# A change to a kernel

A Trainium2 kernel in raw Bass. Each change is traced through the code before it is run; then its result is given, and at the end why.

## The inputs

From the reference program:

~~~python
kernel_name = 'mk_dlrm_tower_d1_rec_r8_5889e6'
~~~

The reference program's inputs, by name, type and shape:

~~~text
dense_ctx: float32 [512, 16]
ids: int32 [512, 32]
tbl_0: float32 [1250, 64]
tbl_1: float32 [1250, 64]
tbl_2: float32 [12500, 64]
tbl_3: float32 [1250, 64]
tbl_4: float32 [12500, 64]
tbl_5: float32 [1250, 64]
tbl_6: float32 [12500, 64]
tbl_7: float32 [1250, 64]
tbl_8: float32 [1000, 64]
tbl_9: float32 [12500, 64]
tbl_10: float32 [125000, 64]
tbl_11: float32 [1250, 64]
tbl_12: float32 [1250, 64]
tbl_13: float32 [12500, 64]
tbl_14: float32 [12500, 64]
tbl_15: float32 [125000, 64]
tbl_16: float32 [1250, 64]
tbl_17: float32 [1000, 64]
tbl_18: float32 [1250, 64]
tbl_19: float32 [125000, 64]
tbl_20: float32 [1250, 64]
tbl_21: float32 [1000, 64]
tbl_22: float32 [1250, 64]
tbl_23: float32 [12500, 64]
tbl_24: float32 [1250, 64]
tbl_25: float32 [1250, 64]
tbl_26: float32 [1250, 64]
tbl_27: float32 [1250, 64]
tbl_28: float32 [1250, 64]
tbl_29: float32 [1250, 64]
tbl_30: float32 [1250, 64]
tbl_31: float32 [1250, 64]
W_top1: float32 [272, 512]
b_top1: float32 [512]
W_top2: float32 [512, 256]
b_top2: float32 [256]
W_top3: float32 [256, 1]
L0_rec_kernel: float32 [64, 496, 64]
L0_rec_W: float32 [256, 496]
L0_rec_b: float32 [256]
~~~

## The kernel

This version passes the check below.

~~~python
from contextlib import ExitStack
import concourse.bass as bass
from concourse import mybir
F32 = mybir.dt.float32
F32R = mybir.dt.float32r
U32 = mybir.dt.uint32
ALU = mybir.AluOpType
ACT = mybir.ActivationFunctionType
P = 128
BATCH = 512
FIELDS = 32
EMB = 64
D1 = 256
CTX = 16
H1, H2 = 512, 256
BT = BATCH // P
CHUNKS = FIELDS // 2
TILES = [(c, i) for c in range(CHUNKS) for i in range(2 * c + 1)]
NT = len(TILES)
GROUPS = NT // 2
COLS = 4
SLOTS = 16
WIN = COLS * SLOTS
WINS = NT // WIN
KS = 8
SLICES = NT // KS
K_RAW = 2
K_RING = 9
T_RING = 3
LEAD = 8
E_RING = 3
G_RING = 4
PROD_RING = 4
def pair_index(i, j):
    return i * FIELDS - i * (i + 1) // 2 + (j - i - 1)
def last_group(c):
    return ((c + 1) ** 2 - 1) // 2
def plan():
    steps, slices = [], 0
    fields = [("parts", 0, 0)] + [("turn", 0, u) for u in range(3)]
    for c in range(1, CHUNKS):
        fields += [("parts", c, 0)] + [("turn", c, u) for u in range(3)]
    done = 0
    for g in range(GROUPS):
        room = (2 * g - KS) // KS + K_RING
        while done < len(fields):
            kind, c, u = fields[done]
            at = c * c - (LEAD if kind == "parts" else LEAD - 2 - 2 * u)
            if c * c > 2 * g + 1 and at > 2 * g + 1:
                break
            if kind == "parts":
                while slices < min(SLICES, room, 2 + 3 * c):
                    steps.append(("split", slices, 0))
                    slices += 1
            steps.append(fields[done])
            done += 1
        while slices < SLICES and KS * slices <= 2 * g + 1 + KS:
            steps.append(("split", slices, 0))
            slices += 1
        steps.append(("group", g, 0))
        if g % 4 == 3 and slices < min(SLICES, room):
            steps.append(("split", slices, 0))
            slices += 1
    return steps
def build(nc, ids, tables, kern, w_pairs, b_int, dense_t, w1, b1, w2, b2, w3, ident, selector, out):
    steps = plan()
    with ExitStack() as ctx:
        def sb(name, shape, dt=F32):
            return ctx.enter_context(nc.sbuf_tensor(name, shape, dt))
        def sem(name):
            return ctx.enter_context(nc.semaphore(name))
        ids_sb = sb("ids_sb", [P, BT, FIELDS], U32)
        gathered = sb("gathered", [P, G_RING, BT, 2 * EMB])
        parts = sb("parts", [P, 2, BT, 2, 2 * EMB])
        x_split = sb("x_split", [P, FIELDS, BATCH], F32R)
        partner = sb("partner", [P, E_RING, BATCH])
        k_raw = sb("k_raw", [P, K_RAW, KS * P])
        k_hi = sb("k_hi", [P, K_RING, KS, P], F32R)
        k_lo = sb("k_lo", [P, K_RING, KS, P], F32R)
        prod = sb("prod", [P, PROD_RING, 2, BATCH])
        pair_sums = sb("pair_sums", [P, WINS, BATCH])
        ident_sb = sb("ident_sb", [P, P])
        sel_sb = sb("sel_sb", [P, 2 * 32 - 2])
        w_pairs_sb = sb("w_pairs_sb", [P, WINS, D1])
        w1c_sb = sb("w1c_sb", [CTX, H1])
        w1_sb = gathered[:, 0:2].rearrange("p r t n -> p (r t n)").rearrange("p (k n) -> p k n", n=H1)
        w2_sb = gathered[:, 2:4].rearrange("p r t n -> p (r t n)").rearrange("p (k n) -> p k n", n=H2)
        w3_sb = sb("w3_sb", [P, H2 // P])
        dense_sb = sb("dense_sb", [CTX, BATCH])
        b_int_sb = sb("b_int_sb", [P, D1 // P])
        b1_sb = sb("b1_sb", [P, H1 // P])
        b2_sb = sb("b2_sb", [P, H2 // P])
        y_sb = sb("y_sb", [1, BATCH])
        h1_sb = prod[:, 0:2].rearrange("p a b n -> p (a b) n")
        z_sb, h2_sb = prod[:, 2], prod[:, 3]
        t_ps = ctx.enter_context(nc.psum_tensor("t_ps", [P, T_RING, 2, BATCH], F32))
        tp_ps = ctx.enter_context(nc.psum_tensor("tp_ps", [P, BATCH], F32))
        sum_ps = ctx.enter_context(nc.psum_tensor("sum_ps", [P, BATCH], F32))
        ids_in = sem("ids_in")
        ident_in = sem("ident_in")
        top_in = sem("top_in")
        late_in = sem("late_in")
        raw_in = [sem(f"raw_in{r}") for r in range(K_RAW)]
        rows_in = [sem(f"rows_in{r}") for r in range(G_RING)]
        k_rounded = sem("k_rounded")
        k_ready = sem("k_ready")
        turned = sem("turned")
        high_ready = sem("high_ready")
        low_ready = sem("low_ready")
        turned_kept = sem("turned_kept")
        t_ready = sem("t_ready")
        prod_ready = sem("prod_ready")
        prod_used = sem("prod_used")
        window_kept = sem("window_kept")
        z_done = sem("z_done")
        z_kept = sem("z_kept")
        h1_done = sem("h1_done")
        h1_kept_a = sem("h1_kept_a")
        h1_kept_v = sem("h1_kept_v")
        h2_done = sem("h2_done")
        h2_kept_a = sem("h2_kept_a")
        h2_kept_v = sem("h2_kept_v")
        y_done = sem("y_done")
        y_kept = sem("y_kept")
        stored = sem("stored")
        block = ctx.enter_context(nc.Block())
        TOP = [(w_pairs_sb[:], w_pairs), (w1c_sb[:], w1[D1:D1 + CTX]),
               (w3_sb[:], w3), (dense_sb[:], dense_t), (b_int_sb[:], b_int), (b1_sb[:], b1), (b2_sb[:], b2)]
        n_top = 16 * len(TOP)
        @block.sync
        def _(sp):
            sp.dma_start(ids_sb[:], ids.bitcast(U32).rearrange("(t p) f -> p t f", p=P)).then_inc(ids_in, 16)
            sp.dma_start(ident_sb[:], ident).then_inc(ident_in, 16)
            sp.dma_start(sel_sb[:], selector).then_inc(ident_in, 16)
            for s in range(SLICES):
                if s >= K_RAW:
                    sp.wait_ge(k_ready, s - K_RAW + 1)
                for half in range(2):
                    sp.dma_start(k_raw[half * EMB:(half + 1) * EMB, s % K_RAW, :],
                                 kern[:, s * KS * P:(s + 1) * KS * P]).then_inc(raw_in[s % K_RAW], 16)
                if s == K_RAW:
                    for dst, src in TOP:
                        sp.dma_start(dst, src).then_inc(top_in, 16)
            sp.wait_ge(turned, 3 * CHUNKS)
            sp.dma_start(w1_sb, w1[0:D1].rearrange("(k p) n -> p k n", p=P)).then_inc(late_in, 16)
            sp.dma_start(w2_sb, w2.rearrange("(k p) n -> p k n", p=P)).then_inc(late_in, 16)
            sp.wait_ge(y_kept, 1)
            sp.dma_start(out.rearrange("b a -> a b"), y_sb[:]).then_inc(stored, 16)
            sp.wait_ge(stored, 16)
        @block.gpsimd
        def _(pool):
            pool.wait_ge(ids_in, 16)
            for c in range(CHUNKS):
                if c >= G_RING:
                    pool.wait_ge(turned, 3 * (c - G_RING) + 3)
                for f in range(2):
                    for t in range(BT):
                        pool.indirect_dma_start(
                            gathered[:, c % G_RING, t, f * EMB:(f + 1) * EMB], None, tables[2 * c + f],
                            bass.IndirectOffsetOnAxis(ap=ids_sb[:, t, 2 * c + f:2 * c + f + 1], axis=0),
                        ).then_inc(rows_in[c % G_RING], 16)
        @block.tensor
        def _(pe):
            def turn(c, u):
                if c == 0 and u == 0:
                    pe.wait_ge(ident_in, 32)
                if u == 0:
                    pe.wait_ge(low_ready, c + 1)
                if 3 * c + u >= 1:
                    pe.wait_ge(turned_kept, 3 * c + u)
                for t in range(BT):
                    rows = parts[:, c % 2, t, u] if u < 2 else gathered[:, c % G_RING, t]
                    mm = pe.transpose(tp_ps[:, t * P:(t + 1) * P], rows, ident_sb[:])
                mm.then_inc(turned, 1)
            def products(g):
                if g >= T_RING:
                    pe.wait_ge(prod_ready, g - T_RING + 1)
                for h in range(2):
                    t = 2 * g + h
                    c, i = TILES[t]
                    s, k = t // KS, t % KS
                    if t % KS == 0:
                        pe.wait_ge(k_ready, s + 1)
                    if i == 0 or (i == 1 and h == 0):
                        pe.wait_ge(turned_kept, 3 * c + 2)
                    pe.matmul(t_ps[:, g % T_RING, h, :], k_hi[:, s % K_RING, k, :], x_split[:, i, :], start=True, stop=False)
                    mm = pe.matmul(t_ps[:, g % T_RING, h, :], k_lo[:, s % K_RING, k, :], x_split[:, i, :],
                                   start=False, stop=True)
                mm.then_inc(t_ready, 1)
            def reduce(q):
                w, k = q // SLOTS, q % SLOTS
                pe.wait_ge(prod_ready, 2 * q + 2)
                if k == 0 and w >= 1:
                    pe.wait_ge(window_kept, w)
                for j in range(COLS):
                    t = COLS * q + j
                    mm = pe.matmul(sum_ps[32 * j:32 * j + 32, :], sel_sb[:, 30 - 2 * k:62 - 2 * k],
                                   prod[:, (t // 2) % PROD_RING, t % 2, :], start=(k == 0), stop=(k == SLOTS - 1),
                                   tile_position=(0, 32 * j))
                mm.then_inc(prod_used, 1)
            for kind, n, u in steps:
                if kind == "turn":
                    turn(n, u)
                if kind == "group":
                    products(n)
                    if n % 2 == 1 and n >= 3:
                        reduce((n - 3) // 2)
            reduce(GROUPS // 2 - 1)
            pe.wait_ge(top_in, n_top)
            pe.wait_ge(window_kept, WINS)
            for m in range(D1 // P):
                for w in range(WINS):
                    mm = pe.matmul(t_ps[:, 0, m, :], w_pairs_sb[:, w, m * P:(m + 1) * P], pair_sums[:, w, :],
                                   start=(w == 0), stop=(w == WINS - 1))
                mm.then_inc(z_done, 1)
            pe.wait_ge(late_in, 32)
            h1_ps = [t_ps[:, 1, 0, :], t_ps[:, 1, 1, :], t_ps[:, 2, 0, :], t_ps[:, 2, 1, :]]
            for n in range(H1 // P):
                pe.matmul(h1_ps[n], w1c_sb[:, n * P:(n + 1) * P], dense_sb[:], start=True, stop=False)
                for m in range(2):
                    if n == 0:
                        pe.wait_ge(z_kept, m + 1)
                    mm = pe.matmul(h1_ps[n], w1_sb[:, m, n * P:(n + 1) * P], z_sb[:, m, :], start=False, stop=(m == 1))
                mm.then_inc(h1_done, 1)
            h2_ps = [tp_ps[:], sum_ps[:]]
            for n in range(H2 // P):
                for m in range(H1 // P):
                    if n == 0:
                        pe.wait_ge(h1_kept_a if m % 2 == 0 else h1_kept_v, m // 2 + 1)
                    mm = pe.matmul(h2_ps[n], w2_sb[:, m, n * P:(n + 1) * P], h1_sb[:, m, :],
                                   start=(m == 0), stop=(m == H1 // P - 1))
                mm.then_inc(h2_done, 1)
            for m in range(H2 // P):
                pe.wait_ge(h2_kept_a if m == 0 else h2_kept_v, 1)
                mm = pe.matmul(t_ps[0:1, 0, 0, :], w3_sb[:, m:m + 1], h2_sb[:, m, :], start=(m == 0),
                               stop=(m == H2 // P - 1))
            mm.then_inc(y_done, 1)
        @block.scalar
        def _(act):
            def keep_window(w):
                act.wait_ge(prod_used, SLOTS * (w + 1))
                act.copy(pair_sums[:, w, :], sum_ps[:]).then_inc(window_kept, 1)
            for kind, n, u in steps:
                if kind == "split":
                    act.wait_ge(raw_in[n % K_RAW], 32 * (n // K_RAW + 1))
                    if n >= K_RING:
                        act.wait_ge(t_ready, (n - K_RING + 1) * KS // 2)
                    act.copy(k_hi[:, n % K_RING].rearrange("p k m -> p (k m)"), k_raw[:, n % K_RAW, :]).then_inc(k_rounded, 1)
                if kind == "parts":
                    act.wait_ge(rows_in[n % G_RING], 2 * BT * 16 * (n // G_RING + 1))
                    if n >= 2:
                        act.wait_ge(turned, 3 * (n - 2) + 2)
                    rows = gathered[:, n % G_RING].rearrange("p t (f e) -> p t f e", f=2)
                    act.copy(parts[:, n % 2, :, :, 0:EMB].bitcast(F32R), rows).then_inc(high_ready, 1)
                if kind == "turn":
                    act.wait_ge(turned, 3 * n + u + 1)
                    if u == 2 and n >= E_RING:
                        act.wait_ge(prod_ready, last_group(n - E_RING) + 1)
                    dst = x_split[:, 2 * n + u, :] if u < 2 else partner[:, n % E_RING, :]
                    act.copy(dst, tp_ps[:]).then_inc(turned_kept, 1)
                if kind == "group" and n % 2 == 1 and n >= 3 and (n - 3) // 2 % SLOTS == SLOTS - 1:
                    keep_window((n - 3) // 2 // SLOTS)
            keep_window(WINS - 1)
            act.wait_ge(top_in, n_top)
            for m in range(2):
                act.wait_ge(z_done, m + 1)
                act.activation(z_sb[:, m, :], t_ps[:, 0, m, :], ACT.Identity, bias=b_int_sb[:, m:m + 1]).then_inc(z_kept, 1)
            act.wait_ge(h1_done, 1)
            act.activation(h1_sb[:, 0, :], t_ps[:, 1, 0, :], ACT.Relu, bias=b1_sb[:, 0:1]).then_inc(h1_kept_a, 1)
            act.wait_ge(h1_done, 3)
            act.activation(h1_sb[:, 2, :], t_ps[:, 2, 0, :], ACT.Relu, bias=b1_sb[:, 2:3]).then_inc(h1_kept_a, 1)
            act.wait_ge(h2_done, 1)
            act.activation(h2_sb[:, 0, :], tp_ps[:], ACT.Relu, bias=b2_sb[:, 0:1]).then_inc(h2_kept_a, 1)
            act.wait_ge(y_done, 1)
            act.copy(y_sb[:], t_ps[0:1, 0, 0, :]).then_inc(y_kept, 1)
        @block.vector
        def _(dve):
            for kind, n, u in steps:
                if kind == "split":
                    dve.wait_ge(k_rounded, n + 1)
                    hi = k_hi[:, n % K_RING].rearrange("p k m -> p (k m)")
                    lo = k_lo[:, n % K_RING].rearrange("p k m -> p (k m)")
                    dve.tensor_tensor(lo, k_raw[:, n % K_RAW, :], hi.bitcast(F32), ALU.subtract).then_inc(k_ready, 1)
                if kind == "parts":
                    dve.wait_ge(high_ready, n + 1)
                    rows = gathered[:, n % G_RING].rearrange("p t (f e) -> p t f e", f=2)
                    dve.tensor_tensor(parts[:, n % 2, :, :, EMB:], rows, parts[:, n % 2, :, :, 0:EMB],
                                      ALU.subtract).then_inc(low_ready, 1)
                if kind == "group":
                    c0, c1 = TILES[2 * n][0], TILES[2 * n + 1][0]
                    dve.wait_ge(t_ready, n + 1)
                    if n >= PROD_RING:
                        dve.wait_ge(prod_used, (n - PROD_RING) // 2 + 1)
                    dve.wait_ge(turned_kept, 3 * c1 + 3)
                    a, b = c0 % E_RING, c1 % E_RING
                    q = partner[:, a:a + 1, :].broadcast_to([P, 2, BATCH])
                    if b == a + 1:
                        q = partner[:, a:b + 1, :]
                    if b < a:
                        q = partner[:, ::-(E_RING - 1), :]
                    dve.tensor_tensor(prod[:, n % PROD_RING], t_ps[:, n % T_RING], q, ALU.mult).then_inc(prod_ready, 1)
            dve.wait_ge(top_in, n_top)
            dve.wait_ge(h1_done, 2)
            dve.tensor_scalar(h1_sb[:, 1, :], t_ps[:, 1, 1, :], b1_sb[:, 1:2], 0.0, ALU.add, ALU.max).then_inc(h1_kept_v, 1)
            dve.wait_ge(h1_done, 4)
            dve.tensor_scalar(h1_sb[:, 3, :], t_ps[:, 2, 1, :], b1_sb[:, 3:4], 0.0, ALU.add, ALU.max).then_inc(h1_kept_v, 1)
            dve.wait_ge(h2_done, 2)
            dve.tensor_scalar(h2_sb[:, 1, :], sum_ps[:], b2_sb[:, 1:2], 0.0, ALU.add, ALU.max).then_inc(h2_kept_v, 1)
def kernel(**inputs):
    import numpy as np
    import concourse.bacc as bacc
    from concourse.bass_utils import run_bass_kernel_spmd
    kern = np.asarray(inputs["L0_rec_kernel"])
    w = np.asarray(inputs["L0_rec_W"])
    kern_tiles = np.zeros((EMB, NT, 2, EMB), kern.dtype)
    w_pairs = np.zeros((P, WINS, D1), w.dtype)
    for t, (c, i) in enumerate(TILES):
        for h in range(2):
            j = 2 * c + h
            if i < j:
                kern_tiles[:, t, h, :] = kern[:, pair_index(i, j), :].T
                q, k = t // COLS, t // COLS % SLOTS
                w_pairs[32 * (t % COLS) + 2 * k + h, q // SLOTS, :] = w[:, pair_index(i, j)]
    selector = np.zeros((P, 62), np.float32)
    selector[0:EMB, 30] = 1
    selector[EMB:P, 31] = 1
    arrays = {
        "ids": np.asarray(inputs["ids"]),
        **{f"tbl_{f}": np.asarray(inputs[f"tbl_{f}"]) for f in range(FIELDS)},
        "kern": kern_tiles.reshape(EMB, NT * P),
        "w_pairs": w_pairs,
        "b_int": np.asarray(inputs["L0_rec_b"]).reshape(-1, P).T,
        "dense_t": np.asarray(inputs["dense_ctx"]).T,
        "w1": np.asarray(inputs["W_top1"]),
        "b1": np.asarray(inputs["b_top1"]).reshape(-1, P).T,
        "w2": np.asarray(inputs["W_top2"]),
        "b2": np.asarray(inputs["b_top2"]).reshape(-1, P).T,
        "w3": np.asarray(inputs["W_top3"]).reshape(-1, P).T,
        "ident": np.eye(P, dtype=np.float32),
        "selector": selector,
    }
    nc = bacc.Bacc("TRN2", target_bir_lowering=False, num_devices=1)
    arrays = {f"in_{name}": np.ascontiguousarray(a) for name, a in arrays.items()}
    aps = {name[3:]: nc.dram_tensor(name, a.shape, mybir.dt.from_np(a.dtype), kind="ExternalInput").ap()
           for name, a in arrays.items()}
    tables = [aps.pop(f"tbl_{f}") for f in range(FIELDS)]
    out = nc.dram_tensor("out_y", (BATCH, 1), F32, kind="ExternalOutput").ap()
    build(nc, tables=tables, out=out, **aps)
    return run_bass_kernel_spmd(nc, [arrays], core_ids=[0]).results[0]["out_y"]
~~~

## The check

Each version is built for the chip and then run in the instruction-level simulator with its race detector on. The run must end, and the outputs must be finite and agree with the reference within bounds. A version can fail by a data race, a semaphore race, a deadlock, NaN or inf, wrong values, a read of memory that it has not written, or a refusal by the build. The simulator fills memory that was never written with NaN and refuses most reads of bytes that still belong to an earlier tile.

## Change 1, to the kernel above

~~~diff
--- before.py
+++ after.py
@@ -25,7 +25,8 @@
 KS = 8
 SLICES = NT // KS
 K_RAW = 2
-K_RING = 9
+K_RING = 10
+POOL_FROM = 12
 T_RING = 3
 LEAD = 8
 E_RING = 3
@@ -36,30 +37,21 @@
 def last_group(c):
     return ((c + 1) ** 2 - 1) // 2
 def plan():
-    steps, slices = [], 0
-    fields = [("parts", 0, 0)] + [("turn", 0, u) for u in range(3)]
-    for c in range(1, CHUNKS):
-        fields += [("parts", c, 0)] + [("turn", c, u) for u in range(3)]
-    done = 0
+    steps, slices, chunks = [], 0, 0
     for g in range(GROUPS):
         room = (2 * g - KS) // KS + K_RING
-        while done < len(fields):
-            kind, c, u = fields[done]
-            at = c * c - (LEAD if kind == "parts" else LEAD - 2 - 2 * u)
-            if c * c > 2 * g + 1 and at > 2 * g + 1:
-                break
-            if kind == "parts":
-                while slices < min(SLICES, room, 2 + 3 * c):
-                    steps.append(("split", slices, 0))
-                    slices += 1
-            steps.append(fields[done])
-            done += 1
+        while chunks < CHUNKS and chunks * chunks - min(LEAD, max(0, 2 * chunks - 2)) <= 2 * g + 1:
+            while slices < min(SLICES, room, 2 + 3 * chunks):
+                steps.append(("split", slices))
+                slices += 1
+            steps.append(("fields", chunks))
+            chunks += 1
         while slices < SLICES and KS * slices <= 2 * g + 1 + KS:
-            steps.append(("split", slices, 0))
+            steps.append(("split", slices))
             slices += 1
-        steps.append(("group", g, 0))
+        steps.append(("group", g))
         if g % 4 == 3 and slices < min(SLICES, room):
-            steps.append(("split", slices, 0))
+            steps.append(("split", slices))
             slices += 1
     return steps
 def build(nc, ids, tables, kern, w_pairs, b_int, dense_t, w1, b1, w2, b2, w3, ident, selector, out):
@@ -71,7 +63,6 @@
             return ctx.enter_context(nc.semaphore(name))
         ids_sb = sb("ids_sb", [P, BT, FIELDS], U32)
         gathered = sb("gathered", [P, G_RING, BT, 2 * EMB])
-        parts = sb("parts", [P, 2, BT, 2, 2 * EMB])
         x_split = sb("x_split", [P, FIELDS, BATCH], F32R)
         partner = sb("partner", [P, E_RING, BATCH])
         k_raw = sb("k_raw", [P, K_RAW, KS * P])
@@ -103,11 +94,17 @@
         raw_in = [sem(f"raw_in{r}") for r in range(K_RAW)]
         rows_in = [sem(f"rows_in{r}") for r in range(G_RING)]
         k_rounded = sem("k_rounded")
-        k_ready = sem("k_ready")
+        k_ready_v = sem("k_ready_v")
+        k_ready_p = sem("k_ready_p")
+        def wait_split(engine, s):
+            if s < POOL_FROM:
+                engine.wait_ge(k_ready_v, s + 1)
+            else:
+                engine.wait_ge(k_ready_p, s - POOL_FROM + 1)
         turned = sem("turned")
         high_ready = sem("high_ready")
         low_ready = sem("low_ready")
-        turned_kept = sem("turned_kept")
+        partner_ready = sem("partner_ready")
         t_ready = sem("t_ready")
         prod_ready = sem("prod_ready")
         prod_used = sem("prod_used")
@@ -134,14 +131,14 @@
             sp.dma_start(sel_sb[:], selector).then_inc(ident_in, 16)
             for s in range(SLICES):
                 if s >= K_RAW:
-                    sp.wait_ge(k_ready, s - K_RAW + 1)
+                    wait_split(sp, s - K_RAW)
                 for half in range(2):
                     sp.dma_start(k_raw[half * EMB:(half + 1) * EMB, s % K_RAW, :],
                                  kern[:, s * KS * P:(s + 1) * KS * P]).then_inc(raw_in[s % K_RAW], 16)
                 if s == K_RAW:
                     for dst, src in TOP:
                         sp.dma_start(dst, src).then_inc(top_in, 16)
-            sp.wait_ge(turned, 3 * CHUNKS)
+            sp.wait_ge(turned, CHUNKS)
             sp.dma_start(w1_sb, w1[0:D1].rearrange("(k p) n -> p k n", p=P)).then_inc(late_in, 16)
             sp.dma_start(w2_sb, w2.rearrange("(k p) n -> p k n", p=P)).then_inc(late_in, 16)
             sp.wait_ge(y_kept, 1)
@@ -150,27 +147,35 @@
         @block.gpsimd
         def _(pool):
             pool.wait_ge(ids_in, 16)
-            for c in range(CHUNKS):
+            def gather(c):
                 if c >= G_RING:
-                    pool.wait_ge(turned, 3 * (c - G_RING) + 3)
+                    pool.wait_ge(turned, c - G_RING + 1)
                 for f in range(2):
                     for t in range(BT):
                         pool.indirect_dma_start(
                             gathered[:, c % G_RING, t, f * EMB:(f + 1) * EMB], None, tables[2 * c + f],
                             bass.IndirectOffsetOnAxis(ap=ids_sb[:, t, 2 * c + f:2 * c + f + 1], axis=0),
                         ).then_inc(rows_in[c % G_RING], 16)
+            for c in range(G_RING - 1):
+                gather(c)
+            for kind, n in steps:
+                if kind == "fields" and n + G_RING - 1 < CHUNKS:
+                    gather(n + G_RING - 1)
+                if kind == "split" and n >= POOL_FROM:
+                    pool.wait_ge(k_rounded, n + 1)
+                    hi = k_hi[:, n % K_RING].rearrange("p k m -> p (k m)")
+                    lo = k_lo[:, n % K_RING].rearrange("p k m -> p (k m)")
+                    pool.tensor_tensor(lo, k_raw[:, n % K_RAW, :], hi.bitcast(F32), ALU.subtract).then_inc(k_ready_p, 1)
         @block.tensor
         def _(pe):
-            def turn(c, u):
-                if c == 0 and u == 0:
+            def turn(c):
+                if c == 0:
                     pe.wait_ge(ident_in, 32)
-                if u == 0:
-                    pe.wait_ge(low_ready, c + 1)
-                if 3 * c + u >= 1:
-                    pe.wait_ge(turned_kept, 3 * c + u)
+                pe.wait_ge(rows_in[c % G_RING], 2 * BT * 16 * (c // G_RING + 1))
+                if c >= 1:
+                    pe.wait_ge(high_ready, 2 * c)
                 for t in range(BT):
-                    rows = parts[:, c % 2, t, u] if u < 2 else gathered[:, c % G_RING, t]
-                    mm = pe.transpose(tp_ps[:, t * P:(t + 1) * P], rows, ident_sb[:])
+                    mm = pe.transpose(tp_ps[:, t * P:(t + 1) * P], gathered[:, c % G_RING, t], ident_sb[:])
                 mm.then_inc(turned, 1)
             def products(g):
                 if g >= T_RING:
@@ -180,9 +185,9 @@
                     c, i = TILES[t]
                     s, k = t // KS, t % KS
                     if t % KS == 0:
-                        pe.wait_ge(k_ready, s + 1)
+                        wait_split(pe, s)
                     if i == 0 or (i == 1 and h == 0):
-                        pe.wait_ge(turned_kept, 3 * c + 2)
+                        pe.wait_ge(low_ready, 2 * c + 2)
                     pe.matmul(t_ps[:, g % T_RING, h, :], k_hi[:, s % K_RING, k, :], x_split[:, i, :], start=True, stop=False)
                     mm = pe.matmul(t_ps[:, g % T_RING, h, :], k_lo[:, s % K_RING, k, :], x_split[:, i, :],
                                    start=False, stop=True)
@@ -198,9 +203,9 @@
                                    prod[:, (t // 2) % PROD_RING, t % 2, :], start=(k == 0), stop=(k == SLOTS - 1),
                                    tile_position=(0, 32 * j))
                 mm.then_inc(prod_used, 1)
-            for kind, n, u in steps:
-                if kind == "turn":
-                    turn(n, u)
+            for kind, n in steps:
+                if kind == "fields":
+                    turn(n)
                 if kind == "group":
                     products(n)
                     if n % 2 == 1 and n >= 3:
@@ -240,24 +245,20 @@
             def keep_window(w):
                 act.wait_ge(prod_used, SLOTS * (w + 1))
                 act.copy(pair_sums[:, w, :], sum_ps[:]).then_inc(window_kept, 1)
-            for kind, n, u in steps:
+            for kind, n in steps:
                 if kind == "split":
                     act.wait_ge(raw_in[n % K_RAW], 32 * (n // K_RAW + 1))
                     if n >= K_RING:
                         act.wait_ge(t_ready, (n - K_RING + 1) * KS // 2)
                     act.copy(k_hi[:, n % K_RING].rearrange("p k m -> p (k m)"), k_raw[:, n % K_RAW, :]).then_inc(k_rounded, 1)
-                if kind == "parts":
-                    act.wait_ge(rows_in[n % G_RING], 2 * BT * 16 * (n // G_RING + 1))
-                    if n >= 2:
-                        act.wait_ge(turned, 3 * (n - 2) + 2)
-                    rows = gathered[:, n % G_RING].rearrange("p t (f e) -> p t f e", f=2)
-                    act.copy(parts[:, n % 2, :, :, 0:EMB].bitcast(F32R), rows).then_inc(high_ready, 1)
-                if kind == "turn":
-                    act.wait_ge(turned, 3 * n + u + 1)
-                    if u == 2 and n >= E_RING:
+                if kind == "fields":
+                    act.wait_ge(turned, n + 1)
+                    if n >= E_RING:
                         act.wait_ge(prod_ready, last_group(n - E_RING) + 1)
-                    dst = x_split[:, 2 * n + u, :] if u < 2 else partner[:, n % E_RING, :]
-                    act.copy(dst, tp_ps[:]).then_inc(turned_kept, 1)
+                    act.copy(partner[:, n % E_RING, :], tp_ps[:]).then_inc(partner_ready, 1)
+                    for f in range(2):
+                        rows = slice(f * EMB, (f + 1) * EMB)
+                        act.copy(x_split[rows, 2 * n + f, :], tp_ps[rows, :]).then_inc(high_ready, 1)
                 if kind == "group" and n % 2 == 1 and n >= 3 and (n - 3) // 2 % SLOTS == SLOTS - 1:
                     keep_window((n - 3) // 2 // SLOTS)
             keep_window(WINS - 1)
@@ -275,23 +276,24 @@
             act.copy(y_sb[:], t_ps[0:1, 0, 0, :]).then_inc(y_kept, 1)
         @block.vector
         def _(dve):
-            for kind, n, u in steps:
-                if kind == "split":
+            for kind, n in steps:
+                if kind == "split" and n < POOL_FROM:
                     dve.wait_ge(k_rounded, n + 1)
                     hi = k_hi[:, n % K_RING].rearrange("p k m -> p (k m)")
                     lo = k_lo[:, n % K_RING].rearrange("p k m -> p (k m)")
-                    dve.tensor_tensor(lo, k_raw[:, n % K_RAW, :], hi.bitcast(F32), ALU.subtract).then_inc(k_ready, 1)
-                if kind == "parts":
-                    dve.wait_ge(high_ready, n + 1)
-                    rows = gathered[:, n % G_RING].rearrange("p t (f e) -> p t f e", f=2)
-                    dve.tensor_tensor(parts[:, n % 2, :, :, EMB:], rows, parts[:, n % 2, :, :, 0:EMB],
-                                      ALU.subtract).then_inc(low_ready, 1)
+                    dve.tensor_tensor(lo, k_raw[:, n % K_RAW, :], hi.bitcast(F32), ALU.subtract).then_inc(k_ready_v, 1)
+                if kind == "fields":
+                    for f in range(2):
+                        dve.wait_ge(high_ready, 2 * n + f + 1)
+                        rows, other = slice(f * EMB, (f + 1) * EMB), slice((1 - f) * EMB, (2 - f) * EMB)
+                        dve.tensor_tensor(x_split[other, 2 * n + f, :], partner[rows, n % E_RING, :],
+                                          x_split[rows, 2 * n + f, :].bitcast(F32), ALU.subtract).then_inc(low_ready, 1)
                 if kind == "group":
                     c0, c1 = TILES[2 * n][0], TILES[2 * n + 1][0]
                     dve.wait_ge(t_ready, n + 1)
                     if n >= PROD_RING:
                         dve.wait_ge(prod_used, (n - PROD_RING) // 2 + 1)
-                    dve.wait_ge(turned_kept, 3 * c1 + 3)
+                    dve.wait_ge(partner_ready, c1 + 1)
                     a, b = c0 % E_RING, c1 % E_RING
                     q = partner[:, a:a + 1, :].broadcast_to([P, 2, BATCH])
                     if b == a + 1:
~~~

### Trace

1. The diff, hunk by hunk.
 - Constants: `K_RING` goes from 9 to 10, and `POOL_FROM = 12` is added.
 - `plan()`: one `("fields", c)` step replaces one `parts` and three `turn` steps.
 - `parts` is removed.
 - Semaphores: `k_ready` is split into `k_ready_v`/`k_ready_p` behind `wait_split`, and `partner_ready` replaces `turned_kept`.
 - Sync: waits use `wait_split` and `turned >= CHUNKS`.
 - GpSimd: gathers follow `steps`, and it subtracts slices 12..31 into `k_lo`.
 - PE: `turn(c)` transposes `gathered` once into `tp_ps`; products wait on `low_ready`.
 - ACT: one `partner` copy and two half-partition `x_split` copies.
 - DVE: slices 0..11, plus two partition-shifted subtracts into `x_split`.

2. Space. `parts` took 2*4*2*128*4 = 8192 bytes per partition. One more ring entry in `k_hi` and `k_lo` takes 2*8*128*4 = 8192 bytes. The total is unchanged to the byte, and PSUM is untouched.

3. Plan. NT = 256, GROUPS = 128, SLICES = 32. Fields 0 and 1 come before group 0 (thresholds 0 and 1, both <= 1). Fields 2 has 4-2 = 2 and comes before group 1; fields 3 has 9-4 = 5 and comes before group 2; fields 15 has 217 and comes before group 108. Chunk c is first used at tile c*c, so every fields step precedes its group. The loop `KS * slices <= 2 * g + 1 + KS` forces slice 31 by g = 120, and its tiles start at group 124. All 16 chunks and 32 slices are emitted.

4. Can ACT wait on a group that comes later in the plan? Split s waits for `t_ready` 4(s-9). Emission under `room` gives s-9 <= (2g-8)//8, so the last group needed is at most g-5. The forced loop's condition admits only much smaller s. Fields n waits for `last_group(n - 3) + 1`: n=3 needs group 0 and sits before group 2; n=4 needs group 1 and sits before group 5; n=15 needs group (169-1)//2 = 84 and sits before 108. All are earlier steps.

5. GpSimd order. Gathers 0, 1, 2 come first with no wait on `turned`. At fields 0 it issues gather 3, also without that wait. At fields n it issues gather n+3, waiting for `turned >= n`, which is PE's turn n-1, an earlier step. PE's turn n needs rows issued at fields n-3. Could a Pool subtract hold up a gather in a cycle? The subtract waits for `k_rounded >= n+1`, from ACT's same step, whose own waits are earlier ones by step 4. No cycle arises.

6. The loop PE → ACT → PE. `turn(c)` waits for `high_ready >= 2c`, from ACT's fields c-1; ACT fields n waits for `turned >= n+1`, from PE's same step. DVE fields n waits for `high_ready` 2n+1 and 2n+2, from the same step. DVE group n waits for `t_ready` n+1 and `prod_used` (n-4)//2+1: for n=4 that is reduce(0), issued after products(3), needing `prod_ready` 2. `keep_window(0)` is at group 33, and reduce(16) follows at group 35. Every wait points to an earlier step or to another engine's part of the same step in an acyclic order.

7. Sync at slice s uses `wait_split(sp, s - K_RAW)`. s=13 waits for split 11, `k_ready_v >= 12`; s=14 waits for split 12, `k_ready_p >= 1`; s=31 waits for split 29, `k_ready_p >= 18`. DVE makes 12 increments and Pool 20. Each releasing subtract waited for the ACT copy through `k_rounded`, so both readers of the `k_raw` slot have finished. The handover closes on these numbers.

8. `k_lo` reuse across engines. Pool split 12 writes slot 2, last written by DVE for slice 2 and read by PE. ACT waits for `t_ready >= 12` before its copy, which is groups 0..11 and therefore tiles 0..23, slices 0..2. Pool waits for `k_rounded >= 13`, behind that copy. PE's first read of slice 12 waits for `k_ready_p >= 1`. All edges are present.

9. `gathered`: the former readers were ACT, DVE and PE; now only the transpose reads the gathered rows. PE waits for `rows_in` 128*(c//4+1), the full total of eight DMAs, and the next eight to that slot wait for `turned >= c+1`. No partial count from two rounds can meet a wait. The late weights load after `turned >= 16`, when all transposes have completed.

10. `tp_ps` is one bank. Turn c waits for `high_ready >= 2c`, the second half copy of chunk c-1. The Trainium skill's PSUM page calls the ScalarE queue strict FIFO, and the increment sits on the last engine instruction rather than a nop. The partner copy precedes it in that queue. DVE does not touch `tp_ps` until the tail; the h2 matmuls there follow `h1_kept_a`, behind all ACT reads of the bank.

11. `partner`: DVE reads slot n%3 in both subtracts and in groups of chunk n. Does `prod_ready` cover the new subtract reads? Fields n-3 precedes `last_group(n-3)` in the same in-order DVE queue, and ACT waits for that group's increment. It does. `partner_ready` is incremented once per chunk, so `c1 + 1` is the right count, and both halves of a straddling group are covered.

12. Values. After the transpose, rows 0..63 hold field 2n and rows 64..127 hold field 2n+1. For f=0 the high part goes to rows 0..63 and the low part to 64..127; for f=1 they swap. Does a swapped order spoil the contraction? Sync loads the same 64-row `kern` into both halves of `k_raw`, so `k_hi` and `k_lo` are identical in both halves and the sum is unchanged. The low part is `partner[rows] - x_split[rows]`, the same field in both operands.

13. `x_split` readiness. PE waits for `low_ready >= 2c+2` at the first tile of chunk c, for c=15 the value 32. DVE makes two increments per chunk, 32 in all. Each low subtract follows the matching high copy, so all 128 rows of fields 2c and 2c+1 are written. Tiles of chunk c use i <= 2c, so no unwritten field is read.

14. Legality. The DVE inputs are both in SBUF and both start at 0 (f=0) or 64 (f=1), the same quadrant, so the two-input hang condition is not met. The output starts at 64 or 0 with 64 partitions; the skill's vector page only describes a changed start quadrant as making an instruction held. Could a shifted output be refused? Its model includes outputs with their own start quadrant, which suggests legality, though no explicit assertion settles it. Pool's subtract uses SBUF only, with each core on its own partitions; the F32R output on Pool is not ruled out, but the Trainium skill does not say. ACT reads PSUM rows 64..127 and writes the same SBUF rows.

15. Weighing. No missing edge, wrong count or cycle was found. The riskiest new access is the DVE write to `x_split[other, ...]` from shifted partitions; its order is closed by `dve.wait_ge(high_ready, 2 * n + f + 1)` and `pe.wait_ge(low_ready, 2 * c + 2)`. What remains is a build rule on the shifted output or on Pool's F32R write. The forecast is a pass.

Verdict before the run: it passes the check (chance of passing: 86 in 100).

### Result

The version passed the check.

## Why change 1 passed

A near version failed with a data race:

~~~text
PsumBankConflict: PSUM bank conflict (core 0): DVE READ(tp_ps) and the earlier Activation READ(tp_ps) both use PSUM bank 6, partitions 0-31, and nothing orders them: the earlier instruction is Activation instruction #5 and engine DVE is only synchronized with Activation instructions through #3.
Prior Instruction I-1780 : ACT TensorCopy out=[dt.float32@partner_set:[[1536, 128], [1, 512]]] in=[dt.float32@tp_ps_set:[[512, 128], [1, 512]]]  update:S[partner_ready]++1
[cut]
~~~

From that version to this one (the hunks that bear on the fault; one other is left out):

~~~diff
--- before.py
+++ after.py
@@ -174,6 +174,5 @@
                 pe.wait_ge(rows_in[c % G_RING], 2 * BT * 16 * (c // G_RING + 1))
                 if c >= 1:
-                    pe.wait_ge(low_ready, 2 * c)
-                    pe.wait_ge(partner_ready, c)
+                    pe.wait_ge(high_ready, 2 * c)
                 for t in range(BT):
                     mm = pe.transpose(tp_ps[:, t * P:(t + 1) * P], gathered[:, c % G_RING, t], ident_sb[:])
@@ -255,9 +254,10 @@
                 if kind == "fields":
                     act.wait_ge(turned, n + 1)
-                    for f in range(2):
-                        act.copy(x_split[0:EMB, 2 * n + f, :], tp_ps[f * EMB:(f + 1) * EMB, :]).then_inc(high_ready, 1)
                     if n >= E_RING:
                         act.wait_ge(prod_ready, last_group(n - E_RING) + 1)
                     act.copy(partner[:, n % E_RING, :], tp_ps[:]).then_inc(partner_ready, 1)
+                    for f in range(2):
+                        rows = slice(f * EMB, (f + 1) * EMB)
+                        act.copy(x_split[rows, 2 * n + f, :], tp_ps[rows, :]).then_inc(high_ready, 1)
                 if kind == "group" and n % 2 == 1 and n >= 3 and (n - 3) // 2 % SLOTS == SLOTS - 1:
                     keep_window((n - 3) // 2 // SLOTS)
@@ -286,6 +286,7 @@
                     for f in range(2):
                         dve.wait_ge(high_ready, 2 * n + f + 1)
-                        dve.tensor_tensor(x_split[EMB:P, 2 * n + f, :], tp_ps[f * EMB:(f + 1) * EMB, :],
-                                          x_split[0:EMB, 2 * n + f, :].bitcast(F32), ALU.subtract).then_inc(low_ready, 1)
+                        rows, other = slice(f * EMB, (f + 1) * EMB), slice((1 - f) * EMB, (2 - f) * EMB)
+                        dve.tensor_tensor(x_split[other, 2 * n + f, :], partner[rows, n % E_RING, :],
+                                          x_split[rows, 2 * n + f, :].bitcast(F32), ALU.subtract).then_inc(low_ready, 1)
                 if kind == "group":
                     c0, c1 = TILES[2 * n][0], TILES[2 * n + 1][0]
~~~

The easiest place to break was `tp_ps`, one PSUM bank that every chunk reuses. In the near version DVE's subtract took `tp_ps[f * EMB:(f + 1) * EMB, :]` after waiting only for `high_ready`. ACT's `partner` copy of the same bank came after both `high_ready` increments, so nothing ordered the two reads. The message names that copy as I-1780, ACT instruction #5, with DVE synchronized only through #3. DVE's instruction is not printed in full; it is likely the first chunk's f = 0 subtract.

The rule comes from the message, and the PSUM skill page agrees: VectorE and ScalarE may not be in one bank and quadrant together, reads included.

Here DVE subtracts from `partner[rows, n % E_RING, :]` in SBUF, so ACT alone reads `tp_ps`. ACT copies `partner` first, so `dve.wait_ge(high_ready, 2 * n + f + 1)` covers both inputs. `pe.wait_ge(high_ready, 2 * c)` holds the next transpose until ACT's last read. The slot of `partner` is reused only after `act.wait_ge(prod_ready, last_group(n - E_RING) + 1)`, which lies behind the old subtracts in DVE's own stream.

On a chip. No chip run of this version is shown, and a pass in the simulator leaves that open.

The trace in hindsight. The forecast was right. Steps 10 and 11 decided it: the bank's readers, and then the reuse of `partner`. Step 10 has one false phrase, "DVE does not touch `tp_ps` until the tail": DVE never touches it here. The tail's `tp_ps` result is read by ACT, and DVE's h2 read is of `sum_ps`. The slip leaves the ordering intact. Step 10 also did not say that moving DVE off the bank is what avoids a conflict between two readers. The counts of the other steps recount correctly. The pass settles, for build and simulator, step 14's two open doubts: the DVE output shifted from partition 0 to 64 and back, and Pool's F32R write.

To carry over. When a second engine is made to consume a PSUM tile, list all readers of its bank and check that reads by different engines are ordered too. If it reads an SBUF copy instead, check that the copy precedes the semaphore it waits on and that the copy's slot outlives the read.
